# A change to a kernel

A Trainium2 kernel in Tile for eight cores. Each change is traced through the code before it is run; then its result is given, and at the end why.

## The inputs

From the reference program:

~~~python
kernel_name = 'mk_flamingo_gated_d1_seqx_r4_356c52'
~~~

The reference program's inputs, by name, type and shape, before any split over the cores:

~~~text
x: bfloat16 [32, 128, 512]
ctx_2048: bfloat16 [32, 128, 512]
g_xattn: bfloat16 [1]
g_ffn: bfloat16 [1]
L0_xattn_q_w: bfloat16 [512, 512]
L0_xattn_q_b: bfloat16 [512]
L0_xattn_k_w: bfloat16 [512, 512]
L0_xattn_k_b: bfloat16 [512]
L0_xattn_v_w: bfloat16 [512, 512]
L0_xattn_v_b: bfloat16 [512]
L0_xattn_k_img_w: bfloat16 [512, 512]
L0_xattn_k_img_b: bfloat16 [512]
L0_xattn_v_img_w: bfloat16 [512, 512]
L0_xattn_v_img_b: bfloat16 [512]
L0_xattn_o_w: bfloat16 [512, 512]
L0_xattn_o_b: bfloat16 [512]
L0_xattn_norm_q_w: bfloat16 [512]
L0_xattn_norm_k_w: bfloat16 [512]
L0_xattn_norm_k_img_w: bfloat16 [512]
L0_ffn_W_fc: bfloat16 [2048, 512]
L0_ffn_W_proj: bfloat16 [512, 2048]
~~~

## The kernel

This version passes the check below.

~~~python
from contextlib import ExitStack
import numpy as np
import concourse.tile as tile
from concourse import mybir
from concourse.libnrt import PhysicalAddress, get_dma_mask_from_physical, logical_to_physical_core_id
from concourse.masks import make_identity
F32 = mybir.dt.float32
BF16 = mybir.dt.bfloat16
ALU = mybir.AluOpType
ACTF = mybir.ActivationFunctionType
AX = mybir.AxisListType
ALL = ("core_a", "core_b", "hbm")
P = 128
NB = 4
D = 512
HID = 2048
ET_ = mybir.EngineType
SCALE = 1.0 / float(np.sqrt(32.0))
def input_shard_spec():
    return {
        "x": (ALL, None, None),
        "ctx_2048": (ALL, None, None),
        "L0_ffn_W_fc": (ALL, None),
        "L0_ffn_W_proj": (None, ALL),
    }
ORDER = """
xst0 sg1 xrs0 vps:hp xst1 xn0 ab1 tg1 as1 vec xrs1 xtp0:tp xn1:G xT0:A km0:s qm0:s sgs1 tg km1:hp ksq0 mask1
xtp1:hp qsq0 kn0:D xT1:D ktp0:u qn0:A sg2 kT0 qtp0:tp xst2 qm1:hp xst3 qT0:A S0 ksq1 xrs2 kn1:A qsq1 val1:G
M02 M03 M00 km2:u ksq2 vm2:s M01 vc2 xrs3 mtp0:tp kn2:A tpw1:hp neg0 qn1:D ST0 E00 qtp1:hp ktp1:tp E03 xn2:G
E02 mine1:D vm0:u ktp2:hp obt kT1 qT1:D E01 vc0 kT2 xtp2:tp xn3:G S1 M11 M10 L0:u xT2:A rLa0 res0 M13 M12
qm2:hp res3 U0:u rLb0 qsq2 aT0 vm1:hp mtp1:tp qn2:A xtp3:u neg1 xT3:A res1 qtp2:hp vc1 ST1 qT2:D E13 E12 send1
E11 as2 op0:hp E10 qm3:u x10 S2 qsq3 st0 M21 L1:tp km3:hp sgs2 vm3:s M23 M22 rLa1 qn3:A rs0 ksq3 rLb1 M20
qtp3:hp yn0:G vc3 mtp2:tp U1:u neg2 kn3:A ytp0:tp ST2 aT1 ktp3:hp yT0:A kT3 qT3:D op1:u E21 x11 E23 F03:hp E20
E22 ab2 R03 res2 st1 S3 M32 L2:u F01:hp F02:s rs1 yn1:G H03 rLa2 U2:u rLb2 M31 R02 R01 ytp1:tp F00:hp M30 M33
yT1:A mtp3:hp aT2 H02 op2:u neg3 R00 ST3 mask2 val2:D E33 E32 x12 E30 F13:hp H01 E31 F10:s R13 tpw2:tp st2
L3:u F11:s rs2 U3:hp rLa3 F12:hp G02:G mine2:D yn2:D rLb3 H00 G03:G H13 aT3 ytp2:hp G00:D R10 R11 yT2:A op3:u
G01:D F23:s G13:G fs0:hp x13 F22:s R12 H10 F20:s st3 G10:D send2 R23 rs3 yn3 fb0 ytp3:tp F21:s yT3:D H12 R20
sp0:hp R22 H20 R21 H11 F33:u F31:s R33 H22 G11:D H23 H21 G12:D F32:u G23:D ra0 F30:hp H33 R31 H31 G21:D r20
y00:hp G22:G R32 G20:G fs2:tp G31:D R30 y01:s fs1:hp H32 G33:D H30 o00 G30:G G32:D y11:hp fb2 fb1 fs3:tp o01
e01 sp1:u y10:s ra1 y21:hp fb3 sp2:tp sp3:u r21 o11 ra2 y20:s o10 e11 ra3 r22 o21 y31:hp e21 o20 e20 r23 o31
y30:s o30 e31 e30
"""
def kernel(tc, ins, outs):
    nc = tc.nc
    out = outs[0]
    x, ctx = ins["x"], ins["ctx_2048"]
    with (
        tc.sbuf_pool(name="const", bufs=1) as cp,
        tc.sbuf_pool(name="work", bufs=2) as wp,
        tc.psum_pool(name="ps", bufs=1) as pp,
        tc.manual_schedule(engines={ET_.PE, ET_.DVE, ET_.Activation, ET_.Pool}),
    ):
        def psum(tag, shape, name, dt=F32):
            return pp.tile(shape, dt, name=name, tag=tag, bufs={"tp": 1, "u": 1, "hp": 2, "s": 4}[tag])
        ctx2 = ctx.rearrange("b t d -> (b t) d")
        xv = x.rearrange("b t d -> t b d")
        ctxT = [cp.tile([P, 4, 256], BF16, name=f"ctxT{h}") for h in range(2)]
        wT = {nm: cp.tile([P, 4, 512], BF16, name="wT_" + nm) for nm in ("k_img_w", "v_img_w", "q_w", "o_w")}
        x_sb = [cp.tile([P, 2, D], BF16, name=f"x_sb{h}") for h in range(2)]
        wf = cp.tile([P, 2, 8, 64], BF16, name="wf")
        wpj = cp.tile([P, 4, 4, 64], BF16, name="wpj")
        wname = {"k": "k_img_w", "q": "q_w", "v": "v_img_w", "o": "o_w"}
        def load_wT(k):
            nc.sync.dma_start_transpose(out=wT[wname[k]][:], in_=ins["L0_xattn_" + wname[k]][:, :])
        vb_bc = cp.tile([P, D], BF16, name="vb_bc")
        ob_bc = cp.tile([P, D], BF16, name="ob_bc")
        kb_row = cp.tile([1, D], BF16, name="kb_row")
        qb_row = cp.tile([1, D], BF16, name="qb_row")
        nc.sync.dma_start_transpose(out=ctxT[0][:], in_=ctx2[0:256, :])
        nc.scalar.dma_start(out=wf[:], in_=ins["L0_ffn_W_fc"].rearrange("(j p) (g e) -> p j g e", p=P, e=64))
        nc.scalar.preload_act_table_set("natural_log_exp_and_others")
        nc.scalar.dma_start(out=x_sb[0][:], in_=xv[:, 0:2, :])
        load_wT("k")
        load_wT("q")
        nc.sync.dma_start(out=wpj[:], in_=ins["L0_ffn_W_proj"].rearrange("(c p) (g e) -> p c g e", p=P, e=64))
        load_wT("v")
        nc.sync.dma_start(out=vb_bc[:], in_=ins["L0_xattn_v_img_b"][None, :].to_broadcast((P, D)))
        nc.sync.dma_start(out=x_sb[1][:], in_=xv[:, 2:4, :])
        nc.sync.dma_start_transpose(out=ctxT[1][:], in_=ctx2[256:512, :])
        load_wT("o")
        nc.sync.dma_start(out=ob_bc[:], in_=ins["L0_xattn_o_b"][None, :].to_broadcast((P, D)))
        vrow = cp.tile([8, P], BF16, name="vrow")
        nc.gpsimd.dma_start(out=kb_row[:], in_=ins["L0_xattn_k_img_b"][None, :])
        for k, nm in ((1, "norm_k_img_w"), (0, "norm_q_w")):
            nc.gpsimd.dma_start(out=vrow[4 * k : 4 * k + 4, :], in_=ins["L0_xattn_" + nm].rearrange("(c p) -> c p", p=P))
        nc.gpsimd.dma_start(out=qb_row[:], in_=ins["L0_xattn_q_b"][None, :])
        ident = cp.tile([P, P], BF16, name="ident")
        make_identity(nc, ident[:])
        g_sb = cp.tile([P, 2], BF16, name="g_sb")
        nc.gpsimd.dma_start(out=g_sb[:, 0:1], in_=ins["g_xattn"][None, :].to_broadcast((P, 1)))
        nc.gpsimd.dma_start(out=g_sb[:, 1:2], in_=ins["g_ffn"][None, :].to_broadcast((P, 1)))
        ones = cp.tile([P, P], BF16, name="ones")
        nc.vector.memset(ones[:], 1.0)
        inv32 = cp.tile([P, 1], F32, name="inv32")
        nc.vector.memset(inv32[:], 1.0 / 32.0)
        eps_ln = cp.tile([P, 1], F32, name="eps_ln")
        nc.vector.memset(eps_ln[:], 1e-5)
        eps_rms = cp.tile([P, 1], F32, name="eps_rms")
        nc.vector.memset(eps_rms[:], 1e-6)
        eps_ffn = cp.tile([P, 1], F32, name="eps_ffn")
        nc.vector.memset(eps_ffn[:], float(np.finfo(np.float32).eps))
        Ms = []
        for b in range(NB):
            m = cp.tile([P, 4, P], BF16, name=f"M{b}")
            nc.vector.memset(m[:], 0.0)
            Ms.append(m)
        wps = psum("s", [P, 4, P], "warm")
        for k in range(12):
            nc.tensor.matmul(wps[:], lhsT=Ms[0][:, 0, :], rhs=Ms[0][:], start=True, stop=True)
        vecs = cp.tile([P, 8], F32, name="vecs")
        wqk = cp.tile([P, 4], F32, name="wqk")
        tg = cp.tile([P, 2], F32, name="tg")
        obias = cp.tile([P, D], F32, name="obias")
        x1 = [cp.tile([P, D], F32, name=f"x1_{b}") for b in range(NB)]
        xnT = [cp.tile([P, 4, P], BF16, name=f"xnT{b}") for b in range(NB)]
        kT = [cp.tile([P, 4, P], BF16, name=f"kT{b}") for b in range(NB)]
        qT = [cp.tile([P, 4, P], BF16, name=f"qT{b}") for b in range(NB)]
        V = [cp.tile([P, D], BF16, name=f"V{b}") for b in range(NB)]
        xn2T = [cp.tile([P, 4, P], BF16, name=f"xn2T{b}") for b in range(NB)]
        o_sb = [cp.tile([P, D], BF16, name=f"o_sb{b}") for b in range(NB)]
        mine1 = cp.tile([P, 2, 4, P], BF16, name="mine1")
        mine2 = cp.tile([P, 2, 4, P], BF16, name="mine2")
        every1 = cp.tile([P, 8, 1024], BF16, name="every1")
        every2 = cp.tile([P, 8, 1024], BF16, name="every2")
        W1 = every1[:].rearrange("p r (j c h) -> p r j c h", j=2, c=4)
        W2 = every2[:].rearrange("p r (j d) -> p r j d", j=2)
        def rstd_of(dst, src, eps, scale=1.0):
            nc.scalar.activation(out=dst, in_=src, func=ACTF.Ln, bias=eps, scale=scale)
            nc.scalar.activation(out=dst, in_=dst, func=ACTF.Exp, scale=-0.5)
        def small(name, w=1):
            return wp.tile([P, w], F32, name=name, tag=name, bufs=4)
        def copy(e, dst, src):
            if e == "A":
                nc.scalar.activation(out=dst, in_=src, func=ACTF.Copy)
            else:
                nc.vector.tensor_copy(out=dst, in_=src)
        ENG = {None: nc.vector, "D": nc.vector, "G": nc.gpsimd}
        xs = [x_sb[b // 2][:, b % 2, :] for b in range(NB)]
        T = {}
        ops = {}
        def op(f):
            ops[f.__name__] = f
            return f
        def transposed(src, t, name):
            tp = psum(t, [P, 4, P], name, BF16)
            for dk in range(4):
                nc.tensor.transpose(tp[:, dk, :], src[:, dk * P : (dk + 1) * P], ident[:])
            return tp
        def layernorm_stats(src, k):
            st = small("st", 6)
            nc.vector.bn_stats(out=st[:], in_=src)
            T[k] = small("mv", 2)
            nc.vector.bn_aggr(out=T[k][:], in_=st[:])
        def layernorm_rstd(k, kr):
            T[kr] = small("rs")
            rstd_of(T[kr][:], T[k][:, 1:2], eps_ln[:])
        def layernorm_apply(e, src, k, kr, kn):
            T[kn] = wp.tile([P, D], BF16, name="xn", tag="xn", bufs=3)
            ENG[e].tensor_scalar(out=T[kn][:], in0=src, scalar1=T[k][:, 0:1], scalar2=T[kr][:], op0=ALU.subtract, op1=ALU.mult)
        @op
        def vps(b, q, e, t):
            T["vps"] = psum(t, [P, 8], "vps", BF16)
            nc.tensor.transpose(T["vps"][:], vrow[:], ident[:8, :8])
        @op
        def vec(b, q, e, t):
            nc.vector.tensor_copy(out=vecs[:], in_=T["vps"][:])
            nc.vector.scalar_tensor_tensor(out=wqk[:], in0=vecs[:, 0:4], scalar=SCALE, in1=vecs[:, 4:8], op0=ALU.mult, op1=ALU.mult)
        @op
        def tga(b, q, e, t):
            nc.scalar.activation(out=tg[:], in_=g_sb[:], func=ACTF.Exp, scale=2.0)
        @op
        def tgd(b, q, e, t):
            nc.vector.tensor_scalar(out=tg[:], in0=tg[:], scalar1=1.0, scalar2=None, op0=ALU.add)
            nc.vector.reciprocal(out=tg[:], in_=tg[:])
            nc.vector.tensor_scalar(out=tg[:], in0=tg[:], scalar1=-2.0, scalar2=1.0, op0=ALU.mult, op1=ALU.add)
        @op
        def obt(b, q, e, t):
            nc.vector.tensor_scalar(out=obias[:], in0=ob_bc[:], scalar1=tg[:, 0:1], scalar2=None, op0=ALU.mult)
        @op
        def res(b, q, e, t):
            nc.gpsimd.tensor_tensor(out=x1[b][:], in0=xs[b], in1=obias[:], op=ALU.add)
        wsh = {1: wf, 2: wpj}
        mine = {1: mine1, 2: mine2}
        def bc(t):
            return t[:].unsqueeze(2).to_broadcast((P, 16, 64))
        def w3(k):
            return wsh[k][:].rearrange("p a g e -> p (a g) e")
        def w_act(k, nm, func):
            T[nm, k] = wp.tile([P, 16, 64], BF16, name=nm, tag=nm, bufs=2)
            nc.scalar.activation(out=T[nm, k][:], in_=w3(k), func=func)
        @op
        def ab(k, q, e, t):
            w_act(k, "ab", ACTF.Abs)
        @op
        def sg(k, q, e, t):
            w_act(k, "sg", ACTF.Sign)
        @op
        def wscale(k, q, e, t):
            asum = small("asum", 16)
            nc.vector.tensor_reduce(out=asum[:], in_=w3(k), axis=AX.X, op=ALU.add, apply_absolute_value=True)
            T["sc", k] = wp.tile([P, 16], BF16, name="sc", tag="sc", bufs=2)
            nc.vector.tensor_scalar(out=T["sc", k][:], in0=asum[:], scalar1=1.0 / 64.0, scalar2=1e-8, op0=ALU.mult, op1=ALU.max)
            T["th", k] = small("th", 16)
            nc.vector.tensor_scalar(out=T["th", k][:], in0=T["sc", k][:], scalar1=0.501953125, scalar2=None, op0=ALU.mult)
        @op
        def mask(k, q, e, t):
            nc.vector.tensor_tensor(out=T["ab", k][:], in0=T["ab", k][:], in1=bc(T["th", k]), op=ALU.is_gt)
        @op
        def sgs(k, q, e, t):
            nc.gpsimd.tensor_tensor(out=T["sg", k][:], in0=T["sg", k][:], in1=bc(T["sc", k]), op=ALU.mult)
        @op
        def val(k, q, e, t):
            ENG[e].tensor_tensor(out=T["ab", k][:], in0=T["ab", k][:], in1=T["sg", k][:], op=ALU.mult)
        @op
        def tpw(k, q, e, t):
            qv = T["ab", k][:].rearrange("p (j g) e -> p j (g e)", j=4 if k == 2 else 2)
            T["tpw", k] = psum(t, [P, 2, 4, P], "tpw", BF16)
            for j in range(2):
                for c in range(4):
                    src = qv[:, c, j * P : (j + 1) * P] if k == 2 else qv[:, j, c * P : (c + 1) * P]
                    nc.tensor.transpose(T["tpw", k][:, j, c, :], src, ident[:])
        @op
        def minew(k, q, e, t):
            copy(e, mine[k][:], T["tpw", k][:])
        @op
        def send(k, q, e, t):
            if k == 1:
                T["cc"] = outer.enter_context(tc.collective(replica_groups=[list(range(8))], shared_outs=[every1[:], every2[:]], sems=2))
            cc, every = T["cc"], every1 if k == 1 else every2
            cc.remote_dma_broadcast_einops(every[:], mine[k][:].rearrange("p j c h -> p (j c h)"), remote_sem=cc.sems[k - 1], repeat="R p f -> S p R f")
            cc.wait_inc(cc.sems[k - 1], 16, acquire=[every[:]])
            if k == 2:
                outer.close()
                T["cc"] = outer.enter_context(tc.collective(replica_groups=[list(range(8))], shared_outs=[t[:] for t in rcv.values()], sems=len(pieces)))
                T["sem"] = dict(zip(pieces, T["cc"].sems))
        @op
        def xst(b, q, e, t):
            layernorm_stats(xs[b], ("xmv", b))
        @op
        def xrs(b, q, e, t):
            layernorm_rstd(("xmv", b), ("xrs", b))
        @op
        def xn(b, q, e, t):
            layernorm_apply(e, xs[b], ("xmv", b), ("xrs", b), ("xn", b))
        @op
        def xtp(b, q, e, t):
            T["xtp", b] = transposed(T["xn", b], t, "xtp")
        @op
        def xT(b, q, e, t):
            copy(e, xnT[b][:], T["xtp", b][:])
        def proj(w, src, bias_row, t, name):
            ps = psum(t, [P, 512], name)
            nc.tensor.matmul(ps[:], lhsT=ones[0:1, :], rhs=bias_row[:], start=True, stop=False)
            for dk in range(4):
                nc.tensor.matmul(ps[:], lhsT=src[:, dk, :], rhs=w[:, dk, :], start=False, stop=dk == 3)
            return ps
        def ctx_of(b):
            return ctxT[b // 2][:, :, (b % 2) * P : (b % 2 + 1) * P]
        @op
        def km(b, q, e, t):
            T["km", b] = proj(wT["k_img_w"], ctx_of(b), kb_row, t, "km")
        @op
        def qm(b, q, e, t):
            T["qm", b] = proj(wT["q_w"], xnT[b], qb_row, t, "qm")
        def rms(k, kr):
            sq = wp.tile([P, D], BF16, name="sq", tag="sq", bufs=2)
            T[kr] = small("ssq")
            nc.scalar.activation(out=sq[:], in_=T[k][:], func=ACTF.Square, accum_out=T[kr][:])
            rstd_of(T[kr][:], T[kr][:], eps_rms[:], scale=1.0 / D)
        def rms_apply(e, k, kr, kn):
            T[kn] = wp.tile([P, D], BF16, name="kqn", tag="kqn", bufs=4)
            if e == "A":
                nc.scalar.activation(out=T[kn][:], in_=T[k][:], func=ACTF.Copy, scale=T[kr][:])
            else:
                nc.vector.tensor_scalar(out=T[kn][:], in0=T[k][:], scalar1=T[kr][:], scalar2=None, op0=ALU.mult)
        @op
        def ksq(b, q, e, t):
            rms(("km", b), ("kr", b))
        @op
        def qsq(b, q, e, t):
            rms(("qm", b), ("qr", b))
        @op
        def kn(b, q, e, t):
            rms_apply(e, ("km", b), ("kr", b), ("kn", b))
        @op
        def qn(b, q, e, t):
            rms_apply(e, ("qm", b), ("qr", b), ("qn", b))
        @op
        def ktp(b, q, e, t):
            T["ktp", b] = transposed(T["kn", b], t, "ktp")
        @op
        def qtp(b, q, e, t):
            T["qtp", b] = transposed(T["qn", b], t, "qtp")
        @op
        def kTo(b, q, e, t):
            nc.vector.tensor_tensor(out=kT[b][:], in0=T["ktp", b][:], in1=wqk[:].unsqueeze(2).to_broadcast((P, 4, P)), op=ALU.mult)
        @op
        def qTo(b, q, e, t):
            copy(e, qT[b][:], T["qtp", b][:])
        @op
        def vm(b, q, e, t):
            T["vm", b] = psum(t, [P, 512], "vm")
            for dk in range(4):
                nc.tensor.matmul(T["vm", b][:], lhsT=ctx_of(b)[:, dk, :], rhs=wT["v_img_w"][:, dk, :], start=dk == 0, stop=dk == 3)
        @op
        def vc(b, q, e, t):
            nc.vector.tensor_tensor(out=V[b][:], in0=T["vm", b][:], in1=vb_bc[:], op=ALU.add)
        @op
        def S(b, q, e, t):
            T["S", b] = [psum("s", [P, 4, P], "S") for _ in range(4)]
            for ob in range(4):
                for i in range(4):
                    r = slice(32 * i, 32 * i + 32)
                    nc.tensor.matmul(T["S", b][i][:, ob, :], lhsT=qT[b][r, ob, :], rhs=kT[b][r, ob, :], start=True, stop=True, tile_position=(32 * i, 0))
        @op
        def M(b, i, e, t):
            nc.vector.tensor_reduce(out=Ms[b][:, :, 32 * i : 32 * i + 1], in_=T["S", b][i][:], axis=AX.X, op=ALU.max, negate=True)
        @op
        def mtp(b, q, e, t):
            T["mtp", b] = psum(t, [P, 4, P], "mtp", BF16)
            for ob in range(4):
                nc.tensor.transpose(T["mtp", b][:, ob, :], Ms[b][:, ob, :], ident[:])
        @op
        def neg(b, q, e, t):
            T["neg", b] = wp.tile([P, 4, P], BF16, name="negm", tag="negm", bufs=2)
            nc.vector.tensor_copy(out=T["neg", b][:], in_=T["mtp", b][:])
        @op
        def ST(b, q, e, t):
            T["E", b] = wp.tile([P, 4, 4, P], BF16, name="E", tag="E", bufs=2)
            T["ST", b] = sts = [psum("s", [P, 4, P], "ST") for _ in range(4)]
            for i in range(4):
                nc.tensor.matmul(sts[i][:], lhsT=ones[32 * i : 32 * i + 1, :], rhs=T["neg", b][32 * i : 32 * i + 1, :, :], start=True, stop=False, tile_position=(32 * i, 0), skip_group_check=True)
            for ob in range(4):
                for i in range(4):
                    r = slice(32 * i, 32 * i + 32)
                    nc.tensor.matmul(sts[i][:, ob, :], lhsT=kT[b][r, ob, :], rhs=qT[b][r, ob, :], start=False, stop=True, tile_position=(32 * i, 0), skip_group_check=True)
        @op
        def E(b, i, e, t):
            nc.scalar.activation(out=T["E", b][:, i], in_=T["ST", b][i][:], func=ACTF.Exp)
        @op
        def L(b, q, e, t):
            T["L", b] = psum(t, [P, 4, P], "L")
            for i in range(4):
                nc.tensor.matmul(T["L", b][32 * i : 32 * i + 32, :, :], lhsT=ones[:, 0:32], rhs=T["E", b][:, i], start=True, stop=True, tile_position=(0, 32 * i))
        @op
        def U(b, q, e, t):
            T["U", b] = psum(t, [P, 4, P], "U")
            for ob in range(4):
                for i in range(4):
                    hd = ob * 4 + i
                    nc.tensor.matmul(T["U", b][32 * i : 32 * i + 32, ob, :], lhsT=V[b][:, 32 * hd : 32 * hd + 32], rhs=T["E", b][:, i, ob, :], start=True, stop=True, tile_position=(0, 32 * i))
        @op
        def rLa(b, q, e, t):
            T["rL", b] = wp.tile([P, 4, P], F32, name="rL", tag="rL", bufs=2)
            nc.scalar.activation(out=T["rL", b][:], in_=T["L", b][:], func=ACTF.Ln)
        @op
        def rLb(b, q, e, t):
            nc.scalar.activation(out=T["rL", b][:], in_=T["rL", b][:], func=ACTF.Exp, scale=-1.0)
        @op
        def aT(b, q, e, t):
            T["aT", b] = wp.tile([P, 4, P], BF16, name="aT", tag="aT", bufs=2)
            nc.vector.tensor_tensor(out=T["aT", b][:], in0=T["U", b][:], in1=T["rL", b][:], op=ALU.mult)
        @op
        def opj(b, q, e, t):
            T["op", b] = psum(t, [P, 512], "op")
            for ob in range(4):
                nc.tensor.matmul(T["op", b][:], lhsT=T["aT", b][:, ob, :], rhs=wT["o_w"][:, ob, :], start=ob == 0, stop=ob == 3)
        @op
        def x1o(b, q, e, t):
            nc.vector.scalar_tensor_tensor(out=x1[b][:], in0=T["op", b][:], scalar=tg[:, 0:1], in1=x1[b][:], op0=ALU.mult, op1=ALU.add)
        @op
        def st(b, q, e, t):
            layernorm_stats(x1[b][:], ("mv", b))
        @op
        def rs(b, q, e, t):
            layernorm_rstd(("mv", b), ("rs", b))
        @op
        def yn(b, q, e, t):
            layernorm_apply(e, x1[b][:], ("mv", b), ("rs", b), ("yn", b))
        @op
        def ytp(b, q, e, t):
            T["ytp", b] = transposed(T["yn", b], t, "ytp")
        @op
        def yT(b, q, e, t):
            copy(e, xn2T[b][:], T["ytp", b][:])
        @op
        def F(b, q, e, t):
            if ("h", b) not in T:
                T["h", b] = wp.tile([P, 16, P], BF16, name="h", tag="h", bufs=4)
                T["h2", b] = wp.tile([P, 16, P], BF16, name="h2", tag="h2", bufs=2)
            T["F", b, q] = psum(t, [P, 4, P], "F")
            for k in range(4):
                kk = 4 * q + k
                for dk in range(4):
                    nc.tensor.matmul(T["F", b, q][:, k, :], lhsT=W1[:, kk // 2, kk % 2, dk, :], rhs=xn2T[b][:, dk, :], start=dk == 0, stop=dk == 3)
        @op
        def R(b, q, e, t):
            T["R", b, q] = wp.tile([P, 4, P], BF16, name="hr", tag="hr", bufs=3)
            nc.scalar.activation(out=T["R", b, q][:], in_=T["F", b, q][:], func=ACTF.Relu)
        @op
        def H(b, q, e, t):
            nc.vector.tensor_tensor(out=T["h", b][:, 4 * q : 4 * q + 4, :], in0=T["R", b, q][:], in1=T["R", b, q][:], op=ALU.mult)
        @op
        def G(b, q, e, t):
            h = T["h", b][:, 4 * q : 4 * q + 4, :]
            ENG[e].tensor_tensor(out=T["h2", b][:, 4 * q : 4 * q + 4, :], in0=h, in1=h, op=ALU.mult)
        @op
        def fs(b, q, e, t):
            T["fs", b] = psum(t, [P, P], "fs")
            for k in range(16):
                g = k % 4
                nc.tensor.matmul(T["fs", b][32 * g : 32 * g + 32, :], lhsT=ones[:, 0:32], rhs=T["h2", b][:, k, :], start=k < 4, stop=k >= 12, tile_position=(0, 32 * g))
        @op
        def fb(b, q, e, t):
            T["fb", b] = wp.tile([P, P], F32, name="fb", tag="fb", bufs=2)
            nc.vector.tensor_copy(out=T["fb", b][:], in_=T["fs", b][:])
        @op
        def sp(b, q, e, t):
            T["sp", b] = psum(t, [P, 1], "sp")
            nc.tensor.matmul(T["sp", b][:], lhsT=T["fb", b][:], rhs=inv32[:], start=True, stop=True)
        @op
        def ra(b, q, e, t):
            T["r2", b] = small("r2")
            rstd_of(T["r2", b][:], T["sp", b][:], eps_ffn[:], scale=1.0 / HID)
        @op
        def r2(b, q, e, t):
            nc.vector.tensor_tensor(out=T["r2", b][:], in0=T["r2", b][:], in1=tg[:, 1:2], op=ALU.mult)
        @op
        def y(b, c, e, t):
            T["y", b, c] = psum(t, [P, 256], "y")
            for kk in range(16):
                nc.tensor.matmul(T["y", b, c][:], lhsT=T["h", b][:, kk, :], rhs=W2[:, kk // 2, kk % 2, 256 * c : 256 * c + 256], start=kk == 0, stop=kk == 15)
        @op
        def o(b, c, e, t):
            sl = slice(256 * c, 256 * c + 256)
            nc.vector.scalar_tensor_tensor(out=o_sb[b][:, sl], in0=T["y", b, c][:], scalar=T["r2", b][:], in1=x1[b][:, sl], op0=ALU.mult, op1=ALU.add)
        pieces = {(0, 1): (0, D), (1, 1): (0, D), (2, 0): (0, 256), (2, 1): (256, 512), (3, 0): (0, 256), (3, 1): (256, 512)}
        rcv = {k: cp.tile([P, 7, hi - lo], BF16, name=f"rcv{k[0]}{k[1]}") for k, (lo, hi) in pieces.items()}
        outv = out.rearrange("(r b) t d -> t r b d", r=8)
        @op
        def emit(b, c, e, t):
            lo, hi = pieces[b, c]
            cc, sm, dst = T["cc"], T["sem"][b, c], rcv[b, c]
            for arm in tc.SwitchCoreId([ET_.Pool, ET_.SP], n=128):
                rank = arm.logical % 8
                phys = [logical_to_physical_core_id(arm.logical - rank + r, arm.node_id_4, trn_type="TRN2") for r in range(8)]
                assert phys[rank] == arm.pa.phys
                masks = [get_dma_mask_from_physical(phys[r], phys[0]) for r in range(8)]
                if rank:
                    pa = PhysicalAddress.from_phys(phys[0], node_id=arm.node_id_4)
                    cc.remote_dma(dst[:, rank - 1, :], o_sb[b][:, lo:hi], remote_sem=sm, pid=pa.pnc, routing_id=pa.rid, dma_engine_mask=masks[rank])
                else:
                    if "entered" not in T or T["entered"] == (b, c):
                        T["entered"] = (b, c)
                        cc.wait_entry_barrier(synchronizes=[r[:] for r in rcv.values()])
                    cc.wait_inc(sm, sum(bin(m).count("1") for m in masks[1:]), acquire=[dst[:]])
                    nc.sync.dma_start(out=outv[:, 1:8, b, lo:hi], in_=dst[:])
            nc.sync.dma_start(out=outv[:, 0, b, lo:hi], in_=o_sb[b][:, lo:hi])
        alias = {"as": "wscale", "mine": "minew", "kT": "kTo", "qT": "qTo", "op": "opj", "x1": "x1o", "e": "emit"}
        whole = {"vps": "vps", "vec": "vec", "tg1": "tga", "tg": "tgd", "obt": "obt"}
        outer = ExitStack()
        for step in ORDER.split():
            nm, *opt = step.split(":")
            eng = next((v for v in opt if v in "DAG"), None)
            tag = next((v for v in opt if v in ("tp", "u", "hp", "s")), None)
            if nm in whole:
                ops[whole[nm]](0, 0, eng, tag)
                continue
            base = max((k for k in [*ops, *alias] if nm.startswith(k) and nm[len(k) :].isdigit()), key=len)
            idx = [int(v) for v in nm[len(base) :]]
            ops[alias.get(base, base)](idx[0], idx[1] if len(idx) > 1 else 0, eng, tag)
        outer.close()
~~~

## The check

Each version is built for the chip and then run in the instruction-level simulator with its race detector on. The run must end, and the outputs must be finite and agree with the reference within bounds. A version can fail by a data race, a semaphore race, a deadlock, NaN or inf, wrong values, a read of memory that it has not written, or a refusal by the build. The simulator fills memory that was never written with NaN and refuses most reads of bytes that still belong to an earlier tile. Tile gives a tile its slot at its first write; tiles of one tag take their slots in the order in which the code first writes them, while other ready work may be reordered; a deadlock over slots is found when the kernel is built.

## Change 1, to the kernel above

~~~diff
--- before.py
+++ after.py
@@ -24,21 +24,19 @@
         "L0_ffn_W_proj": (None, ALL),
     }
 ORDER = """
-xst0 sg1 xrs0 vps:hp xst1 xn0 ab1 tg1 as1 vec xrs1 xtp0:tp xn1:G xT0:A km0:s qm0:s sgs1 tg km1:hp ksq0 mask1
-xtp1:hp qsq0 kn0:D xT1:D ktp0:u qn0:A sg2 kT0 qtp0:tp xst2 qm1:hp xst3 qT0:A S0 ksq1 xrs2 kn1:A qsq1 val1:G
-M02 M03 M00 km2:u ksq2 vm2:s M01 vc2 xrs3 mtp0:tp kn2:A tpw1:hp neg0 qn1:D ST0 E00 qtp1:hp ktp1:tp E03 xn2:G
-E02 mine1:D vm0:u ktp2:hp obt kT1 qT1:D E01 vc0 kT2 xtp2:tp xn3:G S1 M11 M10 L0:u xT2:A rLa0 res0 M13 M12
-qm2:hp res3 U0:u rLb0 qsq2 aT0 vm1:hp mtp1:tp qn2:A xtp3:u neg1 xT3:A res1 qtp2:hp vc1 ST1 qT2:D E13 E12 send1
-E11 as2 op0:hp E10 qm3:u x10 S2 qsq3 st0 M21 L1:tp km3:hp sgs2 vm3:s M23 M22 rLa1 qn3:A rs0 ksq3 rLb1 M20
-qtp3:hp yn0:G vc3 mtp2:tp U1:u neg2 kn3:A ytp0:tp ST2 aT1 ktp3:hp yT0:A kT3 qT3:D op1:u E21 x11 E23 F03:hp E20
-E22 ab2 R03 res2 st1 S3 M32 L2:u F01:hp F02:s rs1 yn1:G H03 rLa2 U2:u rLb2 M31 R02 R01 ytp1:tp F00:hp M30 M33
-yT1:A mtp3:hp aT2 H02 op2:u neg3 R00 ST3 mask2 val2:D E33 E32 x12 E30 F13:hp H01 E31 F10:s R13 tpw2:tp st2
-L3:u F11:s rs2 U3:hp rLa3 F12:hp G02:G mine2:D yn2:D rLb3 H00 G03:G H13 aT3 ytp2:hp G00:D R10 R11 yT2:A op3:u
-G01:D F23:s G13:G fs0:hp x13 F22:s R12 H10 F20:s st3 G10:D send2 R23 rs3 yn3 fb0 ytp3:tp F21:s yT3:D H12 R20
-sp0:hp R22 H20 R21 H11 F33:u F31:s R33 H22 G11:D H23 H21 G12:D F32:u G23:D ra0 F30:hp H33 R31 H31 G21:D r20
-y00:hp G22:G R32 G20:G fs2:tp G31:D R30 y01:s fs1:hp H32 G33:D H30 o00 G30:G G32:D y11:hp fb2 fb1 fs3:tp o01
-e01 sp1:u y10:s ra1 y21:hp fb3 sp2:tp sp3:u r21 o11 ra2 y20:s o10 e11 ra3 r22 o21 y31:hp e21 o20 e20 r23 o31
-y30:s o30 e31 e30
+sg1 as1 ab1 sgs1 xst0 xrs0 xst1 xrs1 km0:s xn0 mask1 vps ksq0 xtp0 kn0:A xT0:D tg1 km1:x ksq1 xn1:G qm0:s vec
+ktp0 kn1:A val1:G as2 qsq0 qn0:A tg xtp1 xT1:D vm1:x kT0 xst2 xrs2 xst3 qm1:x qtp0 qsq1 ktp1 qT0:D xrs3 S0
+qn1:A sg2 vm0:x qtp1 kT1 M00 M01 M03 xn3:G xn2:G km2:x M02 qT1:A vc1 ab2 mtp0 S1 ksq2 neg0 km3:x tpw1 M11 M10
+M13 kn2:A sgs2 xtp2 M12 ST0 mine1:D ksq3 xT2:D kn3:A obt E00 mtp1 neg1 mask2 res1 qm2:x E02 E03 E01 send1 vc0
+ktp2 qsq2 ktp3 kT3 qn2:D ST1 E12 vm3:x kT2 E10 qtp2 E13 val2:G L0 res0 E11 xtp3 qT2:D S2 L1 vc3 M20 U0 rLa0
+rLb0 xT3:A M21 M23 tpw2 M22 rLa1 qm3:x mine2:A U1 rLb1 aT0 mtp2 aT1 op0 neg2 qsq3 x10 ST2 st0 vm2:x qn3:A E21
+E22 rs0 E23 E20 vc2 yn0:D op1 qtp3 ytp0 qT3:A yT0:A x11 L2 st1 U2 S3 rLa2 M33 M32 F02:x M30 res2 F00:x rs1 M31
+F03:s R00 H00 yn1:D mtp3 rLb2 R03 R02 neg3 aT2 F01:x H03 ST3 H02 R01 ytp1 G02:D yT1:D op2 H01 x12 E31 E33 E32
+send2 F11:s G00:D res3 E30 G01:D F13:s L3 G03:G st2 fs0:s R11 U3 rs2 F12:s H11 F10:x rLa3 yn2:D rLb3 R12 R13
+ytp2 G11:G R10 aT3 fb0 op3 yT2:D H12 sp0 F22:s x13 st3 ra0 R22 F23:s F20:x rs3 R23 yn3 G12:G r20 ytp3 R20
+yT3:D F21:s F30:x H10 H13 H23 H20 R21 y01:s R30 G20:D H30 F31:x F33:x H21 F32:x H22 G23:G R33 G13:G G30:G R32
+H33 G22:G H32 G32:D R31 H31 y00:s G33:D G21:D G10:G y11:s o01 fs1:s o00 G31:G fs2:x fb1 fs3:x fb2 e01 sp1
+y10:x ra1 fb3 r21 sp3 sp2 y21:x ra3 ra2 o11 y30:x o10 r23 r22 e11 o21 y20:x y31:x o30 o20 e21 e30 o31 e20 e31
 """
 def kernel(tc, ins, outs):
     nc = tc.nc
@@ -51,7 +49,7 @@
         tc.manual_schedule(engines={ET_.PE, ET_.DVE, ET_.Activation, ET_.Pool}),
     ):
         def psum(tag, shape, name, dt=F32):
-            return pp.tile(shape, dt, name=name, tag=tag, bufs={"tp": 1, "u": 1, "hp": 2, "s": 4}[tag])
+            return pp.tile(shape, dt, name=name, tag=tag or "x", bufs=4)
         ctx2 = ctx.rearrange("b t d -> (b t) d")
         xv = x.rearrange("b t d -> t b d")
         ctxT = [cp.tile([P, 4, 256], BF16, name=f"ctxT{h}") for h in range(2)]
@@ -64,8 +62,10 @@
             nc.sync.dma_start_transpose(out=wT[wname[k]][:], in_=ins["L0_xattn_" + wname[k]][:, :])
         vb_bc = cp.tile([P, D], BF16, name="vb_bc")
         ob_bc = cp.tile([P, D], BF16, name="ob_bc")
-        kb_row = cp.tile([1, D], BF16, name="kb_row")
-        qb_row = cp.tile([1, D], BF16, name="qb_row")
+        kb_row = cp.tile([P, D], BF16, name="kb_row")
+        nc.vector.memset(kb_row[:], 0.0)
+        qb_row = cp.tile([P, D], BF16, name="qb_row")
+        nc.vector.memset(qb_row[:], 0.0)
         nc.sync.dma_start_transpose(out=ctxT[0][:], in_=ctx2[0:256, :])
         nc.scalar.dma_start(out=wf[:], in_=ins["L0_ffn_W_fc"].rearrange("(j p) (g e) -> p j g e", p=P, e=64))
         nc.scalar.preload_act_table_set("natural_log_exp_and_others")
@@ -80,10 +80,10 @@
         load_wT("o")
         nc.sync.dma_start(out=ob_bc[:], in_=ins["L0_xattn_o_b"][None, :].to_broadcast((P, D)))
         vrow = cp.tile([8, P], BF16, name="vrow")
-        nc.gpsimd.dma_start(out=kb_row[:], in_=ins["L0_xattn_k_img_b"][None, :])
+        nc.gpsimd.dma_start(out=kb_row[0:1, :], in_=ins["L0_xattn_k_img_b"][None, :])
         for k, nm in ((1, "norm_k_img_w"), (0, "norm_q_w")):
             nc.gpsimd.dma_start(out=vrow[4 * k : 4 * k + 4, :], in_=ins["L0_xattn_" + nm].rearrange("(c p) -> c p", p=P))
-        nc.gpsimd.dma_start(out=qb_row[:], in_=ins["L0_xattn_q_b"][None, :])
+        nc.gpsimd.dma_start(out=qb_row[0:1, :], in_=ins["L0_xattn_q_b"][None, :])
         ident = cp.tile([P, P], BF16, name="ident")
         make_identity(nc, ident[:])
         g_sb = cp.tile([P, 2], BF16, name="g_sb")
@@ -250,7 +250,7 @@
             copy(e, xnT[b][:], T["xtp", b][:])
         def proj(w, src, bias_row, t, name):
             ps = psum(t, [P, 512], name)
-            nc.tensor.matmul(ps[:], lhsT=ones[0:1, :], rhs=bias_row[:], start=True, stop=False)
+            nc.tensor.matmul(ps[:], lhsT=ones[:], rhs=bias_row[:], start=True, stop=False)
             for dk in range(4):
                 nc.tensor.matmul(ps[:], lhsT=src[:, dk, :], rhs=w[:, dk, :], start=False, stop=dk == 3)
             return ps
@@ -387,7 +387,7 @@
         def F(b, q, e, t):
             if ("h", b) not in T:
                 T["h", b] = wp.tile([P, 16, P], BF16, name="h", tag="h", bufs=4)
-                T["h2", b] = wp.tile([P, 16, P], BF16, name="h2", tag="h2", bufs=2)
+                T["h2", b] = wp.tile([P, 16, P], BF16, name="h2", tag="h2", bufs=4)
             T["F", b, q] = psum(t, [P, 4, P], "F")
             for k in range(4):
                 kk = 4 * q + k
@@ -441,6 +441,7 @@
         def emit(b, c, e, t):
             lo, hi = pieces[b, c]
             cc, sm, dst = T["cc"], T["sem"][b, c], rcv[b, c]
+            nc.sync.dma_start(out=outv[:, 0, b, lo:hi], in_=o_sb[b][:, lo:hi])
             for arm in tc.SwitchCoreId([ET_.Pool, ET_.SP], n=128):
                 rank = arm.logical % 8
                 phys = [logical_to_physical_core_id(arm.logical - rank + r, arm.node_id_4, trn_type="TRN2") for r in range(8)]
@@ -455,14 +456,13 @@
                         cc.wait_entry_barrier(synchronizes=[r[:] for r in rcv.values()])
                     cc.wait_inc(sm, sum(bin(m).count("1") for m in masks[1:]), acquire=[dst[:]])
                     nc.sync.dma_start(out=outv[:, 1:8, b, lo:hi], in_=dst[:])
-            nc.sync.dma_start(out=outv[:, 0, b, lo:hi], in_=o_sb[b][:, lo:hi])
         alias = {"as": "wscale", "mine": "minew", "kT": "kTo", "qT": "qTo", "op": "opj", "x1": "x1o", "e": "emit"}
         whole = {"vps": "vps", "vec": "vec", "tg1": "tga", "tg": "tgd", "obt": "obt"}
         outer = ExitStack()
         for step in ORDER.split():
             nm, *opt = step.split(":")
             eng = next((v for v in opt if v in "DAG"), None)
-            tag = next((v for v in opt if v in ("tp", "u", "hp", "s")), None)
+            tag = next((v for v in opt if v in ("x", "s")), None)
             if nm in whole:
                 ops[whole[nm]](0, 0, eng, tag)
                 continue
~~~

### Trace

1. Hunks in order.
   - ORDER is replaced. It sets the issue order on PE, DVE, Activation and Pool, and the PSUM tag of each step.
   - `psum`: four tags (tp 1, u 1, hp 2, s 4) become `x` and `s`, `bufs=4` each.
   - `kb_row`, `qb_row` become [P, D] with a zero memset; their DMAs now fill row 0 only.
   - `proj`: the bias matmul has K=128 instead of K=1.
   - `h2`: bufs 2 to 4.
   - `emit`: the SP store of the core's own slice moves ahead of the switch.
   - The tag parser accepts `x` and `s`.

2. PSUM space. The largest tiles are [P,4,P] F32 and `tpw` [P,2,4,P] BF16, both 2048 bytes, one bank. 4 + 4 = 8 banks of 8, the same total as 1+1+2+4.

3. SBUF space, since `h2` adds 2 × 4096 bytes.
   - const: ctxT 4096, wT 16384, x_sb 4096, wf+wpj 4096, four bias rows 4096, vrow/ident/ones/g_sb/inv32/eps 928, Ms 4096, vecs/wqk/tg 96, obias 2048, x1 8192, six sets of four 1 KiB tiles 24576, mine 4096, every 32768, rcv 2×7168 + 4×3584 = 28672. Sum 138240.
   - work: xn 3072, ab+sg 8192, sc 64, asum+th 512, st/mv/rs/ssq/r2 640, sq 2048, kqn 4096, negm 2048, E 8192, rL 4096, aT 2048, h 16384, h2 16384, hr 3072, fb 1024. Sum 71872.
   - Total 210112. The Trainium skill's SBUF page gives about 208 KiB usable, 212992. It fits with about 2,700 bytes to spare. The old [1, D] rows already cost 1 KiB per partition.

4. Is the bias still right? `memset(kb_row[:], 0.0)` on DVE precedes the DMA into `kb_row[0:1, :]`; the accesses overlap, so Tile orders them. `lhsT=ones[:]` is [128,128], written in full. Every output is 1·bias plus 127 zeros: the same value, with no unwritten rows read.

5. Slot rule. Must tile n wait for tile n-4 of its tag? In the passing order, `qm1:hp` is written while `km1` still awaits `kn1:A`, and it takes the slot of `xtp1`. So likely any free slot serves, and the live count matters.

6. Tag `x`, live sets in code order.
   - First trips: vps, xtp0; `xT0` frees one; km1; `vec` frees vps; ktp0; `kn1` frees km1; xtp1 goes; vm1; `kT0`; qm1, qtp0, ktp1 give {vm1,qm1,qtp0,ktp1}, 4.
   - `qT0`, `qn1` free two; vm0, qtp1 make 4; `kT1` frees; km2 makes 4; `qT1`, `vc1` free; mtp0, `neg0`; km3, tpw1 give {vm0,km2,km3,tpw1}, 4; `kn2` frees; xtp2 makes 4.
   - Middle: ktp2, ktp3 with qm2 make 3; vm3, qtp2, L0, xtp3 make 4; `qT2` frees; L1 4; `vc3` frees; U0 4; `rLa0`. tpw2, qm3, U1, mtp2, op0 stay at 3.
   - F02, F00 with U2: 3; L3, U3, F10: 3; F31, F33, F32: 3.
   - End: fs2, fs3, sp1, y10; then {y10,sp3,sp2,y21}, 4; `ra3`, `ra2` free two; y30, y20, y31 make at most 3.
   The count never needs a fifth.

7. Tag `s`. km0 and qm0 are gone (`kn0`, `qn0`) before S0. Each S set is read by its four M before ST, and each ST by its four E before the next S: M12 then ST0; E01 then ST1; E11 then S2; M22 then ST2; E20 then S3; M31 and R03 then ST3. F11 is issued with only ST3[0] still live. F13, fs0, F12 hold 3; y01, y00, y11 hold 3, then fs1 replaces y01. No overflow.

8. Tag `hr`, bufs=3. The allocations from R11 to R20 are R11, R12, R13, R10, R22, R23, R20. At `R23`, R13, R10 and R22 are unread: H10, H13 and H22 come later in the code. Does ACT wait for a DVE step that waits for ACT? DVE before H10: `yn3` needs `rs3`, which ACT issues before R23; `r20` needs `ra0`, also earlier; `yT3` needs `ytp3`, whose PE predecessors F23 and F20 have free slots. So H10 runs without R23, R23 takes its slot, and R20 takes H13's. No cycle. The passing order has the same shape: `R22` with R11, R23, R20 live, before `H20`, so the builder accepts such a wait. Later, R30 meets {R22,R21} and fits.

9. Other work tags.
   - `xn` 3: xn3 and xn2 are read by xtp3 and xtp2 before yn0.
   - `kqn` 4: the fifth, kn2, follows ktp0.
   - `E` 2: E21 follows L0 and U0; E31 follows L1 and U1.
   - `rL`, `aT`, `negm`: at most two live.
   - `fb` 2: sp1 precedes fb3.
   - `h`, `h2`: one slot per b.

10. Does every read follow its writer? as1 and sgs1 need only wf and sg1; mask1 follows as1 and ab1; val1 follows both; tpw1 follows val1. Block 2: as2, sg2, ab2, sgs2, mask2, val2, tpw2, mine2, send2. kT0 follows vec; obt follows tg; res0..3 precede x10..x13. U0..U3 follow vc0..vc3. F follows send1 and yT; y01 follows send2 and H00..H03. fs1 follows G10, G11, G12, G13; fs2 follows G21 as its last; fs3 follows G31. sp, ra, r2 precede each o. Nothing is read early.

11. Engine legality. `G`, `val`, `sgs`, `res` and `xn` on Pool touch SBUF only, as the PSUM page requires. `mine2:A` is a ScalarE read of a PSUM bank into SBUF. Row tiles in `S` and `ST` each own a bank, and the column tiles of L, U and fs write different quadrants; the code there is unchanged.

12. send2 stands earlier, before F11. Its broadcast reads mine2, and `acquire=[every[:]]` precedes every y. Closing the first collective while F still reads every1 occurred in the passing order too, where F21 followed send2; every1 gets no later write. All cores run the same order, so the waits are symmetric.

13. `emit`. The moved store reads `o_sb[b][:, lo:hi]` and writes `outv[:, 0, ...]`; the received store writes rows 1:8. Both it and `remote_dma` only read `o_sb`. The first emit is e01, so rank 0 calls `wait_entry_barrier` once, first. e11 follows o11 and o10; e21, e30, e20, e31 each follow their o. Senders and receiver use the same sequence.

14. Weighing. The riskiest new access is R23's write into a three-slot tag with three tiles unread; `H10`, reached by DVE through `rs3` alone on ACT, closes it. The narrow SBUF margin is second, at about 2,700 bytes by the count. No fault was found, so the forecast is a pass.

Verdict before the run: it passes the check (chance of passing: 84 in 100).

### Result

The version passed the check.

## Why change 1 passed

A near version deadlocked:

~~~text
concourse.bass_interp.DeadlockException: Deadlock detected!
Tile h2_1226 (needed by I-1328, InstTensorTensor from kernel.py::406) is waiting for a slot of tag 'h2' (without tag= or offset=, a tile's tag is its name) of pool 'work' (bufs=2); all of that tag's slots are held by h2_1129, h2_975.
If the tiles on a line above must be live at the same time, raise bufs= for their tag or give some of them another tag.
Core 0, ins I-1332, InstTensorTensor from kernel.py::406 deadlocked waiting for instruction I-1328, InstTensorTensor from kernel.py::406 to start in instruction I-1332
[cut]
~~~

From that version to this one:

~~~diff
--- before.py
+++ after.py
@@ -388,5 +388,5 @@
             if ("h", b) not in T:
                 T["h", b] = wp.tile([P, 16, P], BF16, name="h", tag="h", bufs=4)
-                T["h2", b] = wp.tile([P, 16, P], BF16, name="h2", tag="h2", bufs=2)
+                T["h2", b] = wp.tile([P, 16, P], BF16, name="h2", tag="h2", bufs=4)
             T["F", b, q] = psum(t, [P, 4, P], "F")
             for k in range(4):
~~~

The easiest place to break was the first write of the last `h2` tile. In the new ORDER the Pool steps run `G13:G G30:G`, then `G22:G`, later `G10:G`. A slot is given at the first write, and `G30:G` is the first write of block 3's `h2`. `fs0:s` comes before it in the order, so block 0's slot can be free, but blocks 1 and 2 are live: `fs1:s` needs `G10:G` and `fs2:x` needs `G22:G`, both Pool steps placed after `G30:G`. With `bufs=4` each of the four blocks has its own slot and `G30:G` never waits for one.

The near version differs in that one line, `bufs=2`. Its message says the tile `h2_1226`, needed by I-1328, waits while `h2_1129` and `h2_975` hold both slots. They are likely blocks 2 and 1. I-1332, waiting for I-1328 to start, is likely `G22:G` behind `G30:G` on Pool; the message does not name the steps.

In the kernel before the change, two slots sufficed because `fs2:tp` precedes `G31:D`, block 3's first write there, and its inputs `G23:D`, `G21:D`, `G22:G` and `G20:G` come earlier. The deciding rule, slots at first write with one Pool order, comes from the check's text, `manual_schedule` and the message.

The trace in hindsight. The forecast was right. Step 9 decided it with "`h`, `h2`: one slot per b", but it gave no reason why two slots would fail, and step 14 ranked another tag, `hr`, as riskiest.

Step 14 is false in "reached by DVE through `rs3` alone on ACT": before `H10`, DVE also issues `r20`, which needs `ra0` on ACT, as step 8 itself says. `ra0` also precedes `R23`, so the conclusion holds. Step 10 is inexact in "as1 and sgs1 need only wf and sg1": `sgs1` also reads `T["sc", 1]`, which `as1` writes; `as1` stands before `sgs1`, so nothing is read early.

The recounted space total, 210112 bytes with about 2,700 to spare, and the live counts of at most four in `x` and `s` agree with the code. The pass settles the doubts about space, the `R23` wait and the earlier `send2` for the build and the simulator only; no chip run is shown.

To carry over. When a reordering moves the first write of a later tile ahead of the last writes of earlier tiles on the same in-order engine, count how many tiles of that tag are live there and check that `bufs` covers them, or that the freeing reads do not depend on steps queued behind it.
